# Top-k block-gated causal attention with gated output norm and routed low-rank experts

A Trainium2 kernel in raw Bass, and a series of changes to it. Each change is traced through the code, then its result is given.

The kernel normalizes `x`, projects queries, keys and values for 32 heads of 16 dimensions, stores q and k as three bf16 parts, and computes one router weight per token. `all_steps` then walks the heads: TensorE forms score pieces in `S1` and gate scores in `MISC`, VectorE takes row maxima and the top four of 32 key blocks, and a second score pass in `S2` goes through ScalarE's Exp into `prob`. Rows 96 to 127 of `qstack` carry the block mask, with the negated row maximum in row 127, and GpSimd zeroes the part of each diagonal tile that lies in the future. The final phase normalizes and gates the attention result and adds the expert term, in four column groups `n`. The five queues run independently, and counted semaphores order every exchange between them.

## The inputs

The reference program's inputs, by name, type and shape:

~~~text
L0_attn_hidden_states: float32 [1, 2048, 512]
L0_attn_Wq: float32 [512, 512]
L0_attn_Wk: float32 [512, 512]
L0_attn_Wv: float32 [512, 512]
L0_attn_Wo: float32 [512, 512]
L0_attn_Wg1: float32 [16, 512]
L0_attn_Wg2: float32 [512, 16]
L0_attn_o_norm_weight: float32 [16]
L0_ffn_A: float32 [8, 64, 512]
L0_ffn_B: float32 [8, 512, 64]
L0_ffn_Wr: float32 [8, 512]
L0_ffn_br: float32 [8]
~~~

## The kernel

This version passes the check below. Parts that the changes do not touch are left out, as marked.

~~~python
from contextlib import ExitStack
import numpy as np
import concourse.bass as bass
from concourse import mybir
P = 128
S = 2048
D = 512
NH = 32
HD = 16
HH = HD // 2
CH = 64
NC_ = S // CH
TOPK = 4
NE = 8
RANK = 64
NEG = -1e30
MASK = -float(2 ** 46)
KT = D // P
QT = S // P
BW = 512
NB = S // BW
VW = HD + 1
KC = S + NC_
SENT = 3.0e38
HIT = 2.0e38
RMS_EPS = 1e-6
LN_EPS = 1e-5
NPART = 3
RING = 4
F32 = mybir.dt.float32
BF16 = mybir.dt.bfloat16
ALU = mybir.AluOpType
ACT = mybir.ActivationFunctionType
AX = mybir.AxisListType
PIECES = [(i, p) for i in range(QT) for p in range(i // 4 + 1)]
TILES = [(b, j) for b in range(NB) for j in range(4 * b + 4)]
NP_ = len(PIECES)
NG = NP_ // 4
assert len(TILES) == NP_ and NP_ % 8 == 0
LAST_GROUP = {sum(1 for t in TILES if t[0] <= b) // 4 - 1: b for b in range(NB)}
BANK1 = [n % 3 for n in range(NP_)]
BANK1[NP_ - 1] = 1
LEAD = 2
def bank1_before(n):
    k = 1
    while BANK1[(n - k) % NP_] != BANK1[n]:
        k += 1
    return k
def misc_base(h, hi):
    if hi is None or 1 <= hi <= 30:
        return 11 + 5 * (h - 1)
    return {-2: 0, -1: 3, 0: 7, 31: 11 + 5 * 29 + 2, 32: 11 + 5 * 29 + 3}[hi]
def misc_slot(what, hi):
    order = []
    if hi is None or hi + 2 < NH:
        order.append("gates")
    if hi is None or 1 <= hi:
        order.append("merge")
    if hi is None or hi + 2 < NH:
        order += ["mask0", "mask1"]
    if hi is None or 0 <= hi + 1 < NH:
        order.append("max")
    return order.index(what)
def valid(h):
    return not isinstance(h, int) or 0 <= h < NH
def wait(eng, sem, value):
    if isinstance(value, int) and value <= 0:
        return
    eng.wait_ge(sem, value)
def all_steps(eng, step):
    def peeled(h):
        step(h, h % RING, h // RING, h)
    for h in (-2, -1, 0):
        peeled(h)
    with eng.Fori(0, 7) as it:
        for u in range(1, RING + 1):
            step(it * RING + u, u % RING, it + u // RING, None)
    for h in (29, 30, 31, 32):
        peeled(h)
def build(nc, x, wqkv, wlr, wg2, wo, wa, wb, onorm, br, rope, krows, cbias, identf, identb, tri,
          sel, hmean, out):
    q_parts = nc.dram_tensor("q_parts", (NH, NPART, HD, S), BF16, kind="Internal").ap()
    k_parts = nc.dram_tensor("k_parts", (NH, NPART, HD, KC), BF16, kind="Internal").ap()
    u_dram = nc.dram_tensor("u_dram", (NH, P, BW), F32, kind="Internal").ap()
    ew_dram = nc.dram_tensor("ew_dram", (NE, S), F32, kind="Internal").ap()
    xr = x.rearrange("a (n p) d -> p (a n) d", p=P)
    outr = out.rearrange("a (n p) d -> p (a n) d", p=P)
    with ExitStack() as ctx:
        def sb(name, shape, dt):
            return ctx.enter_context(nc.sbuf_tensor(name, shape, dt))
        def sem(name):
            return ctx.enter_context(nc.semaphore(name))
        ps = ctx.enter_context(nc.psum_tensor("ps", [P, 8, BW], F32))
        ARENA = 27000
        arena = sb("arena", [P, ARENA], F32)
        place = {"A": 0, "B": 0}
        def carve(stage, words):
            at = place[stage]
            place[stage] = at + words
            assert place[stage] <= ARENA, (stage, place)
            return arena[:, at:at + words]
# ... lines 102 to 117 left out
        wlr_sb = carve("A", KT * 24).rearrange("p (k n) -> p k n", k=KT)
        ksum = carve("A", 2 * NC_).rearrange("p (k c) -> p k c", k=2)
        kmean = carve("A", 2 * NC_).rearrange("p (k c) -> p k c", k=2)
        kmp = carve("A", NPART * NC_).bitcast(BF16).rearrange("p (k a c) -> p k a c", k=2, a=NPART)
        stats = carve("A", 4 * 6).rearrange("p (t k) -> p t k", t=4)
        mv = carve("A", 4 * 2).rearrange("p (t k) -> p t k", t=4)
        rstd = carve("A", 4)
        LP = NE + 7
        lg = carve("A", QT * LP).rearrange("p (t e) -> p t e", t=QT)
        lghit = carve("A", QT * LP).rearrange("p (t e) -> p t e", t=QT)
        lmax8 = carve("A", QT * 8).rearrange("p (t e) -> p t e", t=QT)
        lexp = carve("A", QT * NE).rearrange("p (t e) -> p t e", t=QT)
        lsum = carve("A", QT)
        ew = carve("A", QT * NE).rearrange("p (t e) -> p t e", t=QT)
        ewT = carve("A", P)
        br_sb = carve("A", NE)
        prob = carve("B", 8 * BW).rearrange("p (s c) -> p s c", s=8)
        vst = carve("B", 2 * QT * VW).rearrange("p (s t w) -> p s t w", s=2, t=QT)
        stage = carve("B", NB * BW).rearrange("p (b c) -> p b c", b=NB)
        merged = carve("B", 2 * BW).rearrange("p (s c) -> p s c", s=2)
        GW = NC_ + TOPK
        gate = carve("B", QT * GW).rearrange("p (t c) -> p t c", t=QT)
        ghit = carve("B", QT * GW).rearrange("p (t c) -> p t c", t=QT)
        top8 = carve("B", QT * 8).rearrange("p (t e) -> p t e", t=QT)
        maskq = carve("B", QT * NC_ // 2).bitcast(BF16).rearrange("p (t c) -> p t c", t=QT)
        mxp = carve("B", 2 * QT * 4).rearrange("p (s t k) -> p s t k", s=2, t=QT)
        mx = carve("B", QT)
        nmax = carve("B", RING * P // 2).bitcast(BF16).rearrange("p (s c) -> p s c", s=RING)
        cbias_sb = carve("B", QT * NC_).rearrange("p (t c) -> p t c", t=QT)
        sel_sb = carve("B", VW)
        wo_sb = carve("B", KT * D).rearrange("p (k n) -> p k n", k=KT)
# ... lines 149 to 160 left out
        usq = kroom[:, 0:2048].rearrange("p (k c) -> p k c", k=KT)
        den = kroom[:, 2048:4096].rearrange("p (k c) -> p k c", k=KT)
        z = prob[:, 0:4, :]
        xres = prob[:, 4:8, :]
# ... lines 165 to 193 left out
        rt_step = sem("rt_step")
        rt_exp = sem("rt_exp")
        ewT_done = sem("ewT_done")
        ewT_read = sem("ewT_read")
        st_ew = sem("st_ew")
        ps_clear = sem("ps_clear")
        b_init = sem("b_init")
        ld_stack = [sem(f"ld_stack{i}") for i in range(RING)]
        ld_max = [sem(f"ld_max{i}") for i in range(RING)]
# ... lines 203 to 205 left out
        exp_done = sem("exp_done")
        tri_begun = sem("tri_begun")
        tri_done = sem("tri_done")
        pv_done = sem("pv_done")
# ... lines 210 to 229 left out
        ms_done = sem("ms_done")
        sqrt_done = sem("sqrt_done")
        c_step = sem("c_step")
        den_read = sem("den_read")
        z_done = sem("z_done")
        o_done = sem("o_done")
        o_read = sem("o_read")
        st_o = sem("st_o")
        UNITS = [(g, n, w) for g in range(2) for n in range(NB) for w in range(2)]
        NU = len(UNITS)
        def pbank(u, half):
            return ps[:, 2 + (2 * u + half) % 4, :]
        S1 = [ps[:, b, :] for b in range(3)]
        S2 = [ps[:, 3 + b, :] for b in range(2)]
        PV = [ps[:, 5 + b, :] for b in range(2)]
        MISC = ps[:, 7, :]
        MISCB = MISC.bitcast(BF16)
        block = ctx.enter_context(nc.Block())
        @block.sync
        def _(sp):
            def load_x(b):
                sp.dma_start(x_sb[:, 4 * (b % 2):4 * (b % 2) + 4, :], xr[:, 4 * b:4 * b + 4, :]).then_inc(ld_x[b], 16)
# ... lines 252 to 265 left out
            sp.dma_start(idb[:], identb).then_inc(ld_k, 16)
            sp.dma_start(tri_sb[:], tri).then_inc(ld_k, 16)
            for u, (g, n, w) in enumerate(UNITS):
                sp.wait_ge(lo_done, u + 1)
# ... lines 270 to 285 left out
            def load_stack(h, s):
                q, k = q_parts[bass.ds(h, 1)], k_parts[bass.ds(h, 1)]
                for dst, src in (
                        (kstack[0:48, s, :], k[:, 0].broadcast_to((3, HD, KC))),
                        (kstack[48:80, s, :], k[:, 1].broadcast_to((2, HD, KC))),
                        (kstack[80:96, s, :], k[:, 2]),
                        (qstack[0:48, s, :], q[:, 0:3]),
                        (qstack[48:80, s, :], q[:, 0:2]),
                        (qstack[80:96, s, :], q[:, 0])):
                    sp.dma_start(dst, src).then_inc(ld_stack[s], 16)
            load_stack(0, 0)
            def step(h, hs, hq, hi):
                ahead = h + 3
                if valid(ahead):
                    wait(sp, s2_done, NP_ * h)
                    load_stack(ahead, (hs + 3) % RING)
                if valid(h - 1):
                    sp.wait_ge(misc_read, misc_base(h, hi) + misc_slot("merge", hi) + 1)
                    sp.dma_start(u_dram[bass.ds(h - 1, 1)], merged[:, (hs - 1) % 2, :]).then_inc(st_u[(hs - 1) % 2], 16)
                if valid(h + 1):
                    sp.wait_ge(misc_read, misc_base(h, hi) + misc_slot("max", hi) + 1)
                    s = (hs + 1) % RING
                    sp.dma_start(qstack[127:128, s, :], nmax[0:QT, s, :]).then_inc(ld_max[s], 16)
# ... lines 309 to 319 left out
            def load_ew(n):
                for m in range(KT):
                    sp.dma_start(ewb[:, n % 2, m, :], ew_dram[2 * m:2 * m + 2, n * BW:(n + 1) * BW].unsqueeze(1)
                                 .broadcast_to((2, RANK, BW))).then_inc(ld_ew[n % 2], 16)
            load_ew(0)
            load_ew(1)
# ... lines 326 to 328 left out
            for n in range(NB):
# ... lines 330 to 332 left out
                for j in range(KT):
                    src = u_dram[8 * j:8 * j + 8]
                    sp.dma_start(u_sb[:, s, j, :], src[:, 32 * n:32 * n + HD, :]).then_inc(ld_u[s], 16)
                    sp.dma_start(l_sb[:, s, j, :], src[:, 32 * n + HD:32 * n + HD + 1, :]
                                 .broadcast_to((8, HD, BW))).then_inc(ld_u[s], 16)
                if n >= 1:
                    sp.wait_ge(o_read, 4 * n)
# ... lines 340 to 351 left out
        def _(pe):
# ... lines 353 to 392 left out
            pe.wait_ge(ld_k, 16 * (RING + 2))
            pe.wait_ge(b_init, 1)
            pe.wait_ge(v_read, QT)
            pe.wait_ge(ewT_read, 1)
            pe.wait_ge(ld_b, 16 * 18)
            def piece(h, hs, n):
                i, p = PIECES[n]
                s, bank = hs % RING, S1[BANK1[n]]
                wait(pe, s1_read, NP_ * h + (n - bank1_before(n) + 1))
                last = p == i // 4
                w = (i % 4 + 1) * P if last else BW
                mm = pe.matmul(bank[:, 0:w], qstack[0:127, s, i * P:(i + 1) * P], kstack[0:127, s, p * BW:p * BW + w],
                               start=True, stop=not last)
                if last:
                    mm = pe.matmul(bank[:, w - P:w], idb[:], tri_sb[:], start=False, stop=True)
                mm.then_inc(s1_done, 1)
            def tile(h, hs, n):
                b, j = TILES[n]
                s, r = hs % RING, max(0, j - 4 * b)
                wait(pe, exp_done, NP_ * h + (n - 1))
                w = BW - r * P
                pe.matmul(S2[n % 2][:, 0:w], kstack[:, s, j * P:(j + 1) * P], qstack[:, s, b * BW + r * P:(b + 1) * BW],
                          start=True, stop=True).then_inc(s2_done, 1)
# ... lines 416 to 432 left out
            def step(h, hs, hq, hi):
                base = misc_base(h, hi)
                def turn(off):
                    return hq + (hs + off) // RING + 1
                for g in range(NG):
                    ahead = (g + LEAD) // NG + 1
                    for t in range(4):
                        if valid(h + ahead):
# ... lines 441 to 443 left out
                            if PIECES[n] == (QT // 2, 0):
                                pe.wait_ge(misc_read, misc_base(h - 1, None if hi is None or hi >= 2 else hi - 1)
                                           + misc_slot("mask1", None if hi is None or hi >= 2 else hi - 1) + 1)
                            piece(h + ahead, hs + ahead, n)
                        if valid(h):
# ... lines 449 to 460 left out
                    if g == 0 and valid(h + 2):
# ... lines 462 to 464 left out
                        for i in range(QT):
                            mm = pe.matmul(MISC[:, i * NC_:(i + 1) * NC_], qstack[0:96, s, i * P:(i + 1) * P],
                                           kstack[0:96, s, S:KC], start=True, stop=True)
                        mm.then_inc(gates_done, 1)
# ... lines 469 to 475 left out
                    if g in (5, 6) and valid(h + 2):
# ... lines 477 to 480 left out
                        for i in range(QT // 2):
                            mm = pe.transpose(MISCB[96:128, i * P:(i + 1) * P], maskq[:, half * QT // 2 + i, :],
                                              idb[:], tile_position=(0, 96))
                        mm.then_inc(maskT_done, 1)
# ... lines 485 to 488 left out
            for n in range(NB):
# ... lines 490 to 501 left out
                for j in range(KT):
                    q = 4 * n + j
                    pe.wait_ge(sq_done, q + 1)
                    wait(pe, den_read, q - 1)
                    pe.matmul(ps[:, 4 + q % 2, :], hmean_sb, usq[:, j, :], start=True, stop=True).then_inc(ms_done, 1)
                pe.wait_ge(z_done, KT * (n + 1))
# ... lines 508 to 511 left out
                    for k in range(KT):
                        pe.matmul(ps[:, 6 + q % 2, :], hm[:, k, t * P:(t + 1) * P], wb_sb[:, k, :], start=(k == 0), stop=False)
                    for k in range(KT):
                        mm = pe.matmul(ps[:, 6 + q % 2, :], z[:, k, t * P:(t + 1) * P], wo_sb[:, k, :],
                                       start=False, stop=(k == KT - 1))
                    mm.then_inc(o_done, 1)
        @block.scalar
        def _(act):
            for n in range(4 * NB):
                if n % 4 == 0:
                    act.wait_ge(ln_step, n + 3)
                    nc.scalar.activation(rstd, rstd, ACT.Sqrt).then_inc(ln_sqrt, 1)
                act.wait_ge(tp_done, n + 1)
                nc.scalar.copy(xnT[:, n % 4, (n // 4) * BW:(n // 4 + 1) * BW], ps[:, n % 2, :]).then_inc(tp_read, 1)
            for u in range(NU + 1):
                if u < NU:
                    act.wait_ge(rot_done, u + 1)
                    if u >= 4:
                        act.wait_ge(st_part[u % 4], 96 * (u // 4))
                    nc.scalar.copy(parts[:, u % 4, :, 0, :], rot[:, u % 4]).then_inc(hi_done, 1)
                if u >= 1:
                    act.wait_ge(res_done, u)
                    nc.scalar.copy(parts[:, (u - 1) % 4, :, 1, :], rot[:, (u - 1) % 4]).then_inc(mid_done, 1)
            act.wait_ge(lr_done, 1)
            nc.scalar.copy(lr[:], ps[:, 6, :]).then_inc(lr_read, 1)
            act.wait_ge(ones_set, 1)
            for t in range(QT):
                act.wait_ge(v_done, t + 1)
                nc.scalar.copy(v4[:, :, t, 0:HD], ps[:, 2 + t % 4, :].rearrange("p (h d) -> p h d", h=NH)).then_inc(v_read, 1)
                if t == 4:
                    act.wait_ge(rt_step, 3)
                    nc.scalar.activation(lexp, lexp, ACT.Exp).then_inc(rt_exp, 1)
            act.wait_ge(ewT_done, 1)
            nc.scalar.copy(ewT, ps[:, 6, 0:P]).then_inc(ewT_read, 1)
            act.wait_ge(b_init, 1)
            def evac(h, b, g):
                act.wait_ge(pv_done, NG * h + g + 1)
                if b == 0:
                    wait(act, merge_done, h)
                    for r in range(4):
                        cp = nc.scalar.copy(stage[0:32 * (r + 1), 0, r * P:(r + 1) * P],
                                            PV[0][0:32 * (r + 1), r * P:(r + 1) * P])
                else:
                    cp = nc.scalar.copy(stage[:, b, :], PV[b % 2])
                cp.then_inc(pv_read, 1)
            def step(h, hs, hq, hi):
                base = misc_base(h, hi)
                for g in range(NG):
                    for t in range(4):
                        if t == 2 and g in (6, 7) and valid(h + 2):
                            half = g - 6
                            act.wait_ge(maskT_done, 2 * (h + 2) + half + 1)
                            nc.scalar.copy(qstack[96:128, (hs + 2) % RING, half * 1024:(half + 1) * 1024],
                                           MISCB[96:128, :]).then_inc(misc_read, 1)
                        if not valid(h):
                            continue
                        n = 4 * g + t
                        b, j = TILES[n]
                        w = BW - max(0, j - 4 * b) * P
                        if t == 0:
                            wait(act, pv_done, NG * h + (g - 1))
                        act.wait_ge(s2_done, NP_ * h + n + 1)
                        nc.scalar.activation(prob[:, n % 8, 0:w], S2[n % 2][:, 0:w], ACT.Exp,
                                             scale=float(HD) ** -0.5).then_inc(exp_done, 1)
                    if g == 0 and valid(h - 1):
                        evac(h - 1, NB - 1, NG - 1)
                    if g - 1 in LAST_GROUP and valid(h):
                        evac(h, LAST_GROUP[g - 1], g - 1)
                    if g == 2 and valid(h - 1):
                        act.wait_ge(merge_done, h)
                        if hi is None or hi >= 3:
                            act.wait_ge(st_u[(hs - 1) % 2], (hq * 2 + (hs - 1) // 2) * 16)
                        nc.scalar.copy(merged[:, (hs - 1) % 2, :], MISC).then_inc(misc_read, 1)
            all_steps(act, step)
            for n in range(NB):
                act.wait_ge(ld_u[n % 2], 128 * (n // 2 + 1))
                if n >= 1:
                    act.wait_ge(z_done, KT * n)
                for j in range(KT):
                    nc.scalar.activation(usq[:, j, :], u_sb[:, n % 2, j, :], ACT.Square).then_inc(sq_done, 1)
                for j in range(KT):
                    nc.scalar.activation(den[:, j, :], l_sb[:, n % 2, j, :], ACT.Square,
                                         scale=RMS_EPS ** 0.5).then_inc(l2_done, 1)
                for j in range(KT):
                    q = 4 * n + j
                    act.wait_ge(g_done, q + 1)
                    nc.scalar.activation(sig[:, j, :], ps[:, q % 2, :], ACT.Sigmoid).then_inc(sig_done, 1)
                for j in range(KT):
                    q = 4 * n + j
                    act.wait_ge(den_read, q + 1)
                    nc.scalar.activation(den[:, j, :], den[:, j, :], ACT.Sqrt).then_inc(sqrt_done, 1)
        @block.vector
        def _(dve):
            nc.vector.memset(ps[:], 0.0).then_inc(ps_clear, 1)
            links = 0
            for b in range(NB):
                dve.wait_ge(ld_x[b], 16)
                sl = 4 * (b % 2)
                for t in range(4):
                    cp = nc.vector.bn_stats(stats[:, t, :], x_sb[:, sl + t, :])
                cp.then_inc(ln_step, 1)
                links += 1
                dve.wait_ge(ln_step, links)
                for t in range(4):
                    cp = nc.vector.bn_aggr(mv[:, t, :], stats[:, t, :])
                cp.then_inc(ln_step, 1)
                links += 1
                dve.wait_ge(ln_step, links)
                nc.vector.tensor_scalar(rstd, mv[:, :, 1], LN_EPS, None, ALU.add).then_inc(ln_step, 1)
                links += 1
                dve.wait_ge(ln_sqrt, b + 1)
                nc.vector.reciprocal(rstd, rstd).then_inc(ln_step, 1)
                links += 1
                dve.wait_ge(ln_step, links)
                for t in range(4):
                    nc.vector.tensor_scalar(x_sb[:, sl + t, :], x_sb[:, sl + t, :], mv[:, t, 0:1], rstd[:, t:t + 1],
                                            ALU.subtract, ALU.mult).then_inc(ln_ready, 1)
            dve.wait_ge(tp_done, 4 * NB)
            def mean_keys(g):
                base = 6 * g
                if g:
                    dve.wait_ge(st_km, 96)
                dve.wait_ge(res_done, 8 * g + 8)
                nc.vector.tensor_scalar(kmean, ksum, 1.0 / CH, None, ALU.mult).then_inc(km_step, 1)
                dve.wait_ge(km_step, base + 1)
                nc.vector.tensor_copy(kmp[:, :, 0, :], kmean).then_inc(km_step, 1)
# ... lines 638 to 646 left out
            for u in range(NU + 2):
# ... lines 648 to 660 left out
                    dve.wait_ge(hi_done, v + 1)
                    if w == 1:
                        if n == 0 and g:
                            dve.wait_ge(km_step, 6 * g)
                        nc.vector.tensor_reduce(ksum[:, :, 8 * n:8 * n + 8],
                                                rot[:, v % 4].rearrange("p a (c k) -> p a c k", k=CH), AX.X,
                                                ALU.add).then_inc(ks_done, 1)
                        dve.wait_ge(ks_done, NB * g + n + 1)
                    nc.vector.tensor_tensor(rot[:, v % 4], rot[:, v % 4], parts[:, v % 4, :, 0, :],
                                            ALU.subtract).then_inc(res_done, 1)
                if u >= 2:
                    v = u - 2
                    g, n, w = UNITS[v]
                    dve.wait_ge(mid_done, v + 1)
                    nc.vector.tensor_tensor(parts[:, v % 4, :, 2, :], rot[:, v % 4], parts[:, v % 4, :, 1, :],
                                            ALU.subtract).then_inc(lo_done, 1)
                    if w == 1 and n == NB - 1:
                        mean_keys(g)
            nc.vector.memset(lg[:, :, NE:LP], SENT)
            nc.vector.memset(lmax8, SENT)
            dve.wait_ge(ld_v, 16 * 3)
            dve.wait_ge(lgT_done, 1)
            nc.vector.tensor_tensor(
                lg[:, :, 0:NE].rearrange("p (q s) e -> p q s e", q=4),
                MISC.rearrange("p (s q r) -> p q s r", s=4, q=4)[:, :, :, 16:16 + NE],
                br_sb.unsqueeze(1).unsqueeze(1).broadcast_to((P, 4, 4, NE)), ALU.add).then_inc(rt_step, 1)
            dve.wait_ge(rt_step, 1)
            nc.vector.tensor_reduce(lmax8[:, :, 0:1], lg[:, :, 0:NE], AX.X, ALU.max).then_inc(rt_step, 1)
            dve.wait_ge(rt_step, 2)
            for t in range(QT):
                nc.vector.match_replace(lghit[:, t, :], lmax8[:, t, :], lg[:, t, :], HIT)
            nc.vector.tensor_tensor(lexp, lg[:, :, 0:NE], lmax8[:, :, 0:1].broadcast_to((P, QT, NE)),
                                    ALU.subtract).then_inc(rt_step, 1)
            dve.wait_ge(rt_exp, 1)
            nc.vector.tensor_reduce(lsum, lexp, AX.X, ALU.add).then_inc(rt_step, 1)
            dve.wait_ge(rt_step, 4)
            nc.vector.tensor_scalar(lsum, lsum, float(RANK), None, ALU.mult).then_inc(rt_step, 1)
            dve.wait_ge(rt_step, 5)
            nc.vector.reciprocal(lsum, lsum).then_inc(rt_step, 1)
            dve.wait_ge(rt_step, 6)
            nc.vector.scalar_tensor_tensor(out=ew, in0=lghit[:, :, 0:NE], scalar=HIT,
                                           in1=lsum.unsqueeze(2).broadcast_to((P, QT, NE)),
                                           op0=ALU.is_equal, op1=ALU.mult).then_inc(rt_step, 1)
            dve.wait_ge(ewT_done, 1)
            dve.wait_ge(v_read, QT)
            dve.wait_ge(ewT_read, 1)
            for s in range(4):
                dve.wait_ge(st_part[s], 96 * NU // 4)
            nc.vector.memset(stage[:, 0, :], 0.0)
            nc.vector.memset(mxp, -SENT)
            nc.vector.memset(gate[:, :, NC_:GW], SENT).then_inc(b_init, 1)
            dve.wait_ge(b_init, 1)
            dve.wait_ge(ld_b, 16 * 18)
            def step(h, hs, hq, hi):
                base = misc_base(h, hi)
                for g in range(NG):
                    ahead = (g + LEAD) // NG + 1
                    for t in range(4):
                        if valid(h + ahead):
                            n = 4 * ((g + LEAD) % NG) + t
                            i, p = PIECES[n]
                            w = (i % 4 + 1) * P if p == i // 4 else BW
                            dve.wait_ge(s1_done, NP_ * (h + ahead) + n + 1)
                            nc.vector.tensor_reduce(mxp[:, (hs + ahead) % 2, i, p:p + 1], S1[BANK1[n]][:, 0:w], AX.X,
                                                    ALU.max).then_inc(s1_read, 1)
                    if g == NG - 1 - LEAD and valid(h + 1):
                        dve.wait_ge(s1_read, NP_ * (h + 2))
                        wait(dve, maxT_done, h + 1)
                        nc.vector.tensor_reduce(mx, mxp[:, (hs + 1) % 2], AX.X, ALU.max).then_inc(mx_ready, 1)
                    if g == 8 and valid(h + 1):
                        dve.wait_ge(maxT_done, h + 2)
                        nc.vector.tensor_scalar(nmax[0:QT, (hs + 1) % RING, :], MISC[0:QT, 0:P], -1.0, None,
                                                ALU.mult).then_inc(misc_read, 1)
                    if not valid(h + 2):
                        continue
                    links = 3 * (h + 2)
                    if g == 0:
                        dve.wait_ge(gates_done, h + 3)
                        nc.vector.tensor_tensor(gate[:, :, 0:NC_], MISC.rearrange("p (t c) -> p t c", t=QT), cbias_sb,
                                                ALU.add).then_inc(misc_read, 1)
                        dve.wait_ge(misc_read, base + misc_slot("gates", hi) + 1)
                    if g in (1, 2):
                        for i in range((g - 1) * 8, g * 8):
                            cp = nc.vector.max(top8[:, i, :], gate[:, i, 0:NC_])
                        if g == 2:
                            cp.then_inc(tk_step, 1)
                            dve.wait_ge(tk_step, links + 1)
                            nc.vector.memset(top8[:, :, TOPK:8], SENT).then_inc(tk_step, 1)
                            dve.wait_ge(tk_step, links + 2)
                    if g in (3, 4):
                        for i in range((g - 3) * 8, (g - 2) * 8):
                            cp = nc.vector.match_replace(ghit[:, i, :], top8[:, i, :], gate[:, i, :], HIT)
                        if g == 4:
                            cp.then_inc(tk_step, 1)
                            dve.wait_ge(tk_step, links + 3)
                            wait(dve, maskT_done, 2 * (h + 2))
                            nc.vector.tensor_scalar(maskq, ghit[:, :, 0:NC_], HIT, MASK, ALU.not_equal,
                                                    ALU.mult).then_inc(mask_ready, 1)
            all_steps(dve, step)
            links = 0
            for n in range(NB):
                dve.wait_ge(ld_ew[n % 2], 64 * (n // 2 + 1))
                if n >= 1:
                    dve.wait_ge(o_done, 4 * n)
                for m in range(KT):
                    q = 4 * n + m
                    dve.wait_ge(h_done, q + 1)
                    nc.vector.tensor_tensor(hm[:, m, :], ps[:, 2 + q % 2, :], ewb[:, n % 2, m, :], ALU.mult).then_inc(hm_done, 1)
                for j in range(KT):
                    q = 4 * n + j
                    dve.wait_ge(ms_done, q + 1)
                    dve.wait_ge(l2_done, q + 1)
                    nc.vector.tensor_tensor(den[:, j, :], ps[:, 4 + q % 2, :], den[:, j, :], ALU.add).then_inc(den_read, 1)
                for j in range(KT):
                    q = 4 * n + j
                    dve.wait_ge(sqrt_done, q + 1)
                    nc.vector.reciprocal(den[:, j, :], den[:, j, :]).then_inc(c_step, 1)
                    dve.wait_ge(c_step, 2 * q + 1)
                    nc.vector.tensor_tensor(den[:, j, :], den[:, j, :], u_sb[:, n % 2, j, :], ALU.mult).then_inc(c_step, 1)
                    dve.wait_ge(c_step, 2 * q + 2)
                    dve.wait_ge(sig_done, q + 1)
                    nc.vector.scalar_tensor_tensor(out=z[:, j, :], in0=den[:, j, :], scalar=onorm_sb, in1=sig[:, j, :],
                                                   op0=ALU.mult, op1=ALU.mult).then_inc(z_done, 1)
                dve.wait_ge(ld_xr, 16 * (n + 1))
                if n >= 1:
                    dve.wait_ge(st_o, 64 * n)
                for t in range(4):
                    q = 4 * n + t
                    dve.wait_ge(o_done, q + 1)
                    nc.vector.tensor_tensor(osb[:, t, :], ps[:, 6 + q % 2, :], xres[:, t, :], ALU.add).then_inc(o_read, 1)
        @block.gpsimd
        def _(pool):
            nc.gpsimd.memset(v4[:, :, :, HD:VW], 1.0).then_inc(ones_set, 1)
            for u in range(NU):
                pool.wait_ge(proj_read, u + 1)
                wait(pool, lo_done, u - 3)
                nc.gpsimd.tensor_tensor(rot[:, u % 4, 0], prod[:, u % 2, 0], prod[:, u % 2, 1], ALU.subtract)
                nc.gpsimd.tensor_tensor(rot[:, u % 4, 1], prod[:, u % 2, 2], prod[:, u % 2, 3], ALU.add).then_inc(rot_done, 1)
            pool.wait_ge(b_init, 1)
            pool.wait_ge(v_read, QT)
            def step(h, hs, hq, hi):
                for g in range(NG):
                    if g == 4 and valid(h + 1):
                        wait(pool, pv_done, NG * h)
                        nc.gpsimd.tensor_copy(vst[:, (hs + 1) % 2].rearrange("p t w -> p (t w)"),
                                              vall[:].rearrange("p (h w) -> p h w", h=NH)[:, bass.ds(h + 1, 1), :]
                                              .rearrange("p h w -> p (h w)")).then_inc(v_staged, 1)
                    if not valid(h):
                        continue
                    for t in range(4):
                        n = 4 * g + t
                        b, j = TILES[n]
                        if j >= 4 * b:
                            pool.wait_ge(exp_done, NP_ * h + n + 1)
                            pool.sem_inc(tri_begun, 1)
                            pb = prob[:, n % 8, 0:P]
                            nc.gpsimd.affine_select(out=pb, in_=pb, compare_op=ALU.is_ge, fill=0.0, base=0,
                                                    pattern=[[1, P]], channel_multiplier=-1).then_inc(tri_done, 1)
            all_steps(pool, step)
def kernel(L0_attn_hidden_states, L0_attn_Wq, L0_attn_Wk, L0_attn_Wv, L0_attn_Wo, L0_attn_Wg1, L0_attn_Wg2,
           L0_attn_o_norm_weight, L0_ffn_A, L0_ffn_B, L0_ffn_Wr, L0_ffn_br):
    import ml_dtypes
    import concourse.bacc as bacc
    from concourse.bass_utils import run_bass_kernel_spmd
    def tiled(w):
        return np.ascontiguousarray(w.reshape(KT, P, -1).transpose(1, 0, 2))
    x = np.ascontiguousarray(L0_attn_hidden_states)
    halves = np.arange(D).reshape(2, 16, 2, HH).transpose(0, 2, 1, 3).reshape(-1)
    wqkv = np.stack([tiled(np.asarray(L0_attn_Wq).T[:, halves]), tiled(np.asarray(L0_attn_Wk).T[:, halves]),
                     tiled(np.asarray(L0_attn_Wv).T)])
    wlr = tiled(np.concatenate([np.asarray(L0_attn_Wg1).T, np.asarray(L0_ffn_Wr).T], axis=1))
    bf = ml_dtypes.bfloat16
    pos = np.arange(S, dtype=np.float32)
    inv = (np.float32(1.0) / np.float32(10000.0) ** (np.arange(0, HD, 2, dtype=np.float32) / np.float32(HD))).astype(np.float32)
    ang = pos[None, :] * inv[:, None]
    rope = np.tile(np.stack([np.cos(ang), np.sin(ang)], axis=1), (16, 1, 1)).astype(np.float32)
    krows = (np.arange(NC_)[:, None] == np.arange(S)[None, :] // CH).astype(bf)
    krows[NC_ - 1] = 1
    tok = (np.arange(QT)[None, :] * P + np.arange(P)[:, None]) // CH
    ids = np.arange(NC_)[None, None, :]
    cbias = np.where(ids > tok[:, :, None], NEG, np.where(ids == tok[:, :, None], -NEG, 0.0)).astype(np.float32)
    tri = np.where(np.arange(P)[None, :] > np.arange(P)[:, None], MASK, 0.0).astype(bf)
    sel = np.zeros((P, VW), np.float32)
    for r in range(4):
        sel[32 * r:32 * r + VW] = np.eye(VW)
    hmean = np.kron(np.eye(8), np.full((HD, HD), 1.0 / HD)).astype(np.float32)
    arrays = {
        "x": x, "wqkv": wqkv, "wlr": wlr, "wg2": np.ascontiguousarray(np.asarray(L0_attn_Wg2).T),
        "wo": tiled(np.asarray(L0_attn_Wo).T), "wa": tiled(np.asarray(L0_ffn_A).reshape(NE * RANK, D).T),
        "wb": tiled(np.asarray(L0_ffn_B).transpose(0, 2, 1).reshape(NE * RANK, D)),
        "onorm": np.asarray(L0_attn_o_norm_weight).reshape(HD, 1), "br": np.asarray(L0_ffn_br),
        "rope": rope, "krows": krows, "cbias": cbias, "identf": np.eye(P, dtype=np.float32),
        "identb": np.eye(P).astype(bf), "tri": tri, "sel": sel, "hmean": hmean,
    }
    nc = bacc.Bacc("TRN2", target_bir_lowering=False, num_devices=1)
    args = [nc.dram_tensor(n, a.shape, mybir.dt.from_np(a.dtype), kind="ExternalInput").ap() for n, a in arrays.items()]
    out = nc.dram_tensor("out", x.shape, F32, kind="ExternalOutput").ap()
    nc.disable_value_cache = True
    build(nc, *args, out)
    r = run_bass_kernel_spmd(nc, [arrays], core_ids=[0])
    return r.results[0]["out"]
~~~

## The check

Each version is built for the chip and then run in the instruction-level simulator with its race detector on. The run must end, and the outputs must be finite and agree with the reference within bounds. A version can fail by a data race (a PSUM bank conflict among them), a semaphore race, a deadlock, NaN or inf, wrong values, a read of memory that it has not written, or a refusal by the build. The simulator fills memory that was never written with NaN and refuses most reads of bytes that still belong to an earlier tile.

## Change 1, to the kernel above

This one passes the check and is taken as given; some later changes start from it.

~~~diff
--- before.py
+++ after.py
@@ -754,7 +754,7 @@
                             cp.then_inc(tk_step, 1)
                             dve.wait_ge(tk_step, links + 3)
                             wait(dve, maskT_done, 2 * (h + 2))
-                            nc.vector.tensor_scalar(maskq, ghit[:, :, 0:NC_], HIT, MASK, ALU.not_equal,
+                            nc.vector.tensor_scalar(maskq, ghit[:, :, 0:NC_], HIT, NEG, ALU.not_equal,
                                                     ALU.mult).then_inc(mask_ready, 1)
             all_steps(dve, step)
             links = 0
@@ -812,7 +812,7 @@
                         b, j = TILES[n]
                         if j >= 4 * b:
                             pool.wait_ge(exp_done, NP_ * h + n + 1)
-                            pool.sem_inc(tri_begun, 1)
+                            pool.wait_ge(b_init, 1)
                             pb = prob[:, n % 8, 0:P]
                             nc.gpsimd.affine_select(out=pb, in_=pb, compare_op=ALU.is_ge, fill=0.0, base=0,
                                                     pattern=[[1, P]], channel_multiplier=-1).then_inc(tri_done, 1)
@@ -839,7 +839,7 @@
     tok = (np.arange(QT)[None, :] * P + np.arange(P)[:, None]) // CH
     ids = np.arange(NC_)[None, None, :]
     cbias = np.where(ids > tok[:, :, None], NEG, np.where(ids == tok[:, :, None], -NEG, 0.0)).astype(np.float32)
-    tri = np.where(np.arange(P)[None, :] > np.arange(P)[:, None], MASK, 0.0).astype(bf)
+    tri = np.where(np.arange(P)[None, :] > np.arange(P)[:, None], NEG, 0.0).astype(bf)
     sel = np.zeros((P, VW), np.float32)
     for r in range(4):
         sel[32 * r:32 * r + VW] = np.eye(VW)
~~~

## Change 2, to the kernel above

~~~diff
--- before.py
+++ after.py
@@ -540,7 +540,7 @@
                 nc.scalar.copy(v4[:, :, t, 0:HD], ps[:, 2 + t % 4, :].rearrange("p (h d) -> p h d", h=NH)).then_inc(v_read, 1)
                 if t == 4:
                     act.wait_ge(rt_step, 3)
-                    nc.scalar.activation(lexp, lexp, ACT.Exp).then_inc(rt_exp, 1)
+                    nc.scalar.activation(lexp, lg[:, :, 0:NE], ACT.Exp).then_inc(rt_exp, 1)
             act.wait_ge(ewT_done, 1)
             nc.scalar.copy(ewT, ps[:, 6, 0:P]).then_inc(ewT_read, 1)
             act.wait_ge(b_init, 1)
~~~

The change makes the ScalarE Exp of the router read `lg[:, :, 0:NE]` instead of `lexp`, still writing its result to `lexp`. Two things are to be checked: whether the reciprocal of `lsum` that goes into `ew` is still the chosen expert's softmax probability divided by `RANK`, and whether `rt_step` orders the Exp after VectorE's writes of `lg` and `lexp`.

`lg[:, :, 0:NE]` holds a token's eight raw logits l_k with the bias added. With that source `lexp` becomes exp(l_k), and `lsum` turns into 1/(64·Σexp(l_k)) after the sum, the factor `float(RANK)` and the `reciprocal`. `scalar_tensor_tensor` multiplies this by 1.0 where `lghit` equals `HIT`, so the chosen expert gets 1/(64·Σexp(l_k)). Its softmax probability over 64 is exp(m)/(64·Σexp(l_k)), with m the row maximum in `lmax8[:, :, 0:1]`. A numerator of 1 is right only when m was subtracted before the Exp, so `ew` is off by exp(-m): 0.37 times for m = 1, 2.7 times for m = -1.

VectorE's increments of `rt_step` are 1 for `lg`, 2 for the maximum and 3 for the subtraction into `lexp`. `act.wait_ge(rt_step, 3)` precedes the Exp, and `dve.wait_ge(rt_exp, 1)` precedes the sum, so both buffers are ordered.

`ewb`, loaded from `ew_dram`, multiplies the hidden products in `hm`. Each token's expert term is scaled by exp(-m), and the output has wrong values.

Verdict: it gives wrong values.

Result: the version gave wrong values.

~~~text
output 0 (1, 2048, 512): relative error 5.479e-01 (under 2e-2 is asked for); farthest at (0, 1417, 50): 75.33938598632812 for -1.4600799083709717
~~~

## Change 3, on top of change 1

~~~diff
--- before.py
+++ after.py
@@ -14,7 +14,6 @@
 NE = 8
 RANK = 64
 NEG = -1e30
-MASK = -float(2 ** 46)
 KT = D // P
 QT = S // P
 BW = 512
@@ -689,7 +688,7 @@
             dve.wait_ge(rt_step, 2)
             for t in range(QT):
                 nc.vector.match_replace(lghit[:, t, :], lmax8[:, t, :], lg[:, t, :], HIT)
-            nc.vector.tensor_tensor(lexp, lg[:, :, 0:NE], lmax8[:, :, 0:1].broadcast_to((P, QT, NE)),
+            nc.vector.tensor_tensor(lg[:, :, 0:NE], lg[:, :, 0:NE], lmax8[:, :, 0:1].broadcast_to((P, QT, NE)),
                                     ALU.subtract).then_inc(rt_step, 1)
             dve.wait_ge(rt_exp, 1)
             nc.vector.tensor_reduce(lsum, lexp, AX.X, ALU.add).then_inc(rt_step, 1)
@@ -812,7 +811,7 @@
                         b, j = TILES[n]
                         if j >= 4 * b:
                             pool.wait_ge(exp_done, NP_ * h + n + 1)
-                            pool.wait_ge(b_init, 1)
+                            pool.sem_inc(tri_begun, 1)
                             pb = prob[:, n % 8, 0:P]
                             nc.gpsimd.affine_select(out=pb, in_=pb, compare_op=ALU.is_ge, fill=0.0, base=0,
                                                     pattern=[[1, P]], channel_multiplier=-1).then_inc(tri_done, 1)
~~~

The change removes the constant `MASK`, makes VectorE write the shifted router logits into `lg` instead of `lexp`, and increments `tri_begun` again in place of the repeated wait on `b_init`. Two things are to be checked: whether `lexp` holds the shifted logits when ScalarE's Exp reads it, and whether the `match_replace` calls have read `lg` before the subtraction overwrites it.

ScalarE's Exp keeps `lexp` as source and destination, released by `act.wait_ge(rt_step, 3)`. The third increment comes from the subtraction, whose output is now `lg[:, :, 0:NE]`. The shifted logits therefore stand in `lg`, and the Exp reads a `lexp` that this step no longer fills.

The other place is reached earlier, because the subtraction runs before its own increment to 3. Sixteen `match_replace` calls each read the 15 columns of one row of `lg`. `dve.wait_ge(rt_step, 2)` stands before the first of them; none carries a `then_inc`, and no wait stands between them and the subtraction. Next on the queue the subtraction writes columns 0 to 7 of all 16 rows.

The Trainium skill's page on VectorE calls the drain between two ops a start-to-start gap and no data-visibility fence. It measures stale data for read-after-write; for this write-after-read the race detector's demand for a semaphore decides. Already the call with t = 0 reads row 0 of `lg` with nothing ordering the write after it, so the version fails with a data race in the arena.

Verdict: it fails with a data race.

Result: the version failed with a data race.

~~~text
RaceCondition: Single-core race (core 0)
WRITE(arena) without proper synchronization with prior op READ(arena) which is DVE instruction #178, but this WRITE is only synchronized with DVE instructions through #177.
Prior Instruction I-10345 : DVE MatchReplace wait:S[rt_step]>=2 out=[dt.float32@arena_set+25172:[[27000, 128], [1, 15]]] in=[dt.float32@arena_set+25412:[[27000, 128], [1, 8]], dt.float32@arena_set+24932:[[27000, 128], [1, 15]]] imm_value=2e+38 
Current Instruction I-10361 : DVE TensorTensor out=[dt.float32@arena_set+24932:[[27000, 128], [15, 16], [1, 8]]] in=[dt.float32@arena_set+24932:[[27000, 128], [15, 16], [1, 8]], dt.float32@arena_set+25412:[[27000, 128], [8, 16], [0, 8]]] op=AluOpType.subtract  update:S[rt_step]++1
~~~

## Change 4, on top of change 1

This one passes the check and is taken as given; a later change starts from it.

~~~diff
--- before.py
+++ after.py
@@ -14,7 +14,6 @@
 NE = 8
 RANK = 64
 NEG = -1e30
-MASK = -float(2 ** 46)
 KT = D // P
 QT = S // P
 BW = 512
@@ -812,7 +811,7 @@
                         b, j = TILES[n]
                         if j >= 4 * b:
                             pool.wait_ge(exp_done, NP_ * h + n + 1)
-                            pool.wait_ge(b_init, 1)
+                            pool.sem_inc(tri_begun, 1)
                             pb = prob[:, n % 8, 0:P]
                             nc.gpsimd.affine_select(out=pb, in_=pb, compare_op=ALU.is_ge, fill=0.0, base=0,
                                                     pattern=[[1, P]], channel_multiplier=-1).then_inc(tri_done, 1)
~~~

## Change 5, to the kernel above

~~~diff
--- before.py
+++ after.py
@@ -754,7 +754,7 @@
                             cp.then_inc(tk_step, 1)
                             dve.wait_ge(tk_step, links + 3)
                             wait(dve, maskT_done, 2 * (h + 2))
-                            nc.vector.tensor_scalar(maskq, ghit[:, :, 0:NC_], HIT, MASK, ALU.not_equal,
+                            nc.vector.tensor_scalar(maskq, ghit[:, :, 0:NC_], HIT, NEG, ALU.not_equal,
                                                     ALU.mult).then_inc(mask_ready, 1)
             all_steps(dve, step)
             links = 0
~~~

The change multiplies the not-selected flags by `NEG` instead of `MASK` when VectorE writes `maskq`, while `tri` keeps `MASK`. Two things are to be checked: whether -1e30 passes through the bf16 `maskq`, the transpose and `qstack` as a finite value that adds nothing to selected blocks, and whether `mx` is still each query's maximum over permitted keys with the two masks of different size.

`ALU.not_equal` gives 1.0 for a block that was not selected and 0.0 for a selected one, so `maskq` holds -1e30 or -0.0. bf16 has the exponent range of fp32, so -1e30 is finite there. The Trainium skill's PSUM page says that a transpose writes its input dtype uncast, and ScalarE copies `MISCB[96:128, :]` into `qstack[96:128, ...]`. `krows` gives a key 1 in its block's row and 0 in the others that `piece` uses. A selected block receives 1·(-0.0) and products 0·(-1e30), all zeros, so its scores are unchanged; an unselected one receives about -1e30, except block 31, whose row 127 `piece` leaves out.

`cbias` adds 1e30 to the query's own block, which is therefore always among the four. `tri` is nonzero only for keys strictly after the query, so the key at the query's own position keeps its plain score. Future keys of the diagonal tile hold about -7.0e13 if their block is selected or is block 31, else about -1e30. Both lie far below any score, so `mx` is the maximum over permitted keys. In `S2` unselected keys of blocks 0 to 30 reach Exp near -2.5e29 and give 0; those of block 31 lie in the future part of the last diagonal tile, which `affine_select` zeroes as it does in every diagonal tile.

Verdict: it passes the check.

Result: the version passed the check.

## Change 6, to the kernel above

~~~diff
--- before.py
+++ after.py
@@ -839,7 +839,7 @@
     tok = (np.arange(QT)[None, :] * P + np.arange(P)[:, None]) // CH
     ids = np.arange(NC_)[None, None, :]
     cbias = np.where(ids > tok[:, :, None], NEG, np.where(ids == tok[:, :, None], -NEG, 0.0)).astype(np.float32)
-    tri = np.where(np.arange(P)[None, :] > np.arange(P)[:, None], MASK, 0.0).astype(bf)
+    tri = np.where(np.arange(P)[None, :] > np.arange(P)[:, None], NEG, 0.0).astype(bf)
     sel = np.zeros((P, VW), np.float32)
     for r in range(4):
         sel[32 * r:32 * r + VW] = np.eye(VW)
~~~

The change fills the upper triangle of the host array `tri` with `NEG` instead of `MASK`, while `maskq` keeps `MASK`. Two things are to be checked: whether the identity matmul that adds `tri` to a diagonal piece leaves the scores on and below the diagonal unchanged, and whether `mx` is finite and taken only over permitted keys where `tri` and `maskq` are added together.

The second matmul of a diagonal piece has `idb` as stationary operand and `tri_sb` as moving one, so entry (q, k) is 1·tri[q, k] plus 127 products with a factor 0. -1e30 is finite in bf16, so 0·(-1e30) is zero and no NaN arises. For k ≤ q, `tri` is 0. The first matmul, `start=True`, wrote columns 0 to w; the second, `start=False`, covers `w - P:w`. By the Trainium skill's PSUM page it adds where `has_written` is set, so scores on and below the diagonal keep their values.

For k > q the entry is about -1e30 when the block is selected. When it is not, -2^46 is also added, unless it is block 31, whose row 127 `piece` leaves out; fp32 spacing near 1e30 is about 7.6e22, so 7.0e13 is lost and the sum stays near -1e30, far inside fp32's 3.4e38. For k ≤ q in an unselected block it is the score minus 2^46. The key k = q has `tri` 0, and `cbias` puts its block first with +1e30, so every row contains at least one plain score. `mx` is thus finite and the maximum over permitted keys, and `nmax` is its negation in bf16.

Verdict: it passes the check.

Result: the version passed the check.

## Change 7, on top of change 4

~~~diff
--- before.py
+++ after.py
@@ -14,6 +14,7 @@
 NE = 8
 RANK = 64
 NEG = -1e30
+MASK = -float(2 ** 46)
 KT = D // P
 QT = S // P
 BW = 512
@@ -593,12 +594,12 @@
                                          scale=RMS_EPS ** 0.5).then_inc(l2_done, 1)
                 for j in range(KT):
                     q = 4 * n + j
+                    act.wait_ge(den_read, q + 1)
+                    nc.scalar.activation(den[:, j, :], den[:, j, :], ACT.Sqrt).then_inc(sqrt_done, 1)
+                for j in range(KT):
+                    q = 4 * n + j
                     act.wait_ge(g_done, q + 1)
                     nc.scalar.activation(sig[:, j, :], ps[:, q % 2, :], ACT.Sigmoid).then_inc(sig_done, 1)
-                for j in range(KT):
-                    q = 4 * n + j
-                    act.wait_ge(den_read, q + 1)
-                    nc.scalar.activation(den[:, j, :], den[:, j, :], ACT.Sqrt).then_inc(sqrt_done, 1)
         @block.vector
         def _(dve):
             nc.vector.memset(ps[:], 0.0).then_inc(ps_clear, 1)
~~~

The change defines `MASK` again and, in ScalarE's final phase, moves the loop of Sqrt on `den` ahead of the loop of Sigmoid into `sig`. Two things are to be checked: whether TensorE can issue all matmuls counted by `ms_done` for an `n` before ScalarE signals any `sig_done` of that `n`, and whether VectorE reads `den` and `sig` only after both are written.

For n = 0 TensorE's four `ms_done` matmuls are followed directly by `pe.wait_ge(z_done, KT * (n + 1))`. Each `z` needs `sig_done`, and each Sigmoid needs its gate matmul, counted by `g_done`. All four gate matmuls therefore stand before the `ms_done` matmuls in TensorE's queue. Their outputs are `ps[:, q % 2, :]`, two banks for q = 0 to 3. The third would overwrite bank 0, which Sigmoid q = 0 reads, so TensorE holds it until `sig_done` is 1.

ScalarE's queue is strict FIFO. After its Squares it stops at `act.wait_ge(den_read, q + 1)` with q = 0, and every Sigmoid lies behind the four Sqrts, so `sig_done` stays 0. VectorE makes the first `den_read` only past `dve.wait_ge(h_done, q + 1)` and then `dve.wait_ge(ms_done, q + 1)`. `ms_done` stays 0 behind the third gate matmul. ScalarE waits on VectorE, VectorE on TensorE, TensorE on ScalarE.

VectorE's reads are guarded: `reciprocal` waits for `sqrt_done`, and `scalar_tensor_tensor` for `sig_done`. The final phase deadlocks at its first `n`.

Verdict: it deadlocks.

Result: the version deadlocked.

~~~text
DeadlockException: Deadlock detected!
simulate(): machine quiescent with 53 timeline(s) still parked — deadlock:
  core 0 I-12899: parked on SemWait { wait: SyncWait { sync_type: semaphore, id: 175, ant_name: Some("h_done"), wait_mode: sem_ge_imm, wait_value: Some(1), wait_reg: None }, receive_overhead_ns: 7 }
  core 0 I-12901: parked on DeviceAcquire { device: Engine { engine: DVE, component: WAIT_STAGE }, role: OTHER, parts: DeviceParts { mask: 65535, mode: 0 } }
  core 0 I-12903: parked on DeviceAcquire { device: Engine { engine: DVE, component: WAIT_STAGE }, role: OTHER, parts: DeviceParts { mask: 65535, mode: 0 } }
  core 0 I-12905: parked on DeviceAcquire { device: Engine { engine: DVE, component: WAIT_STAGE }, role: OTHER, parts: DeviceParts { mask: 65535, mode: 0 } }
[cut]
~~~
